# A change to a kernel

A Trainium2 kernel in raw Bass. Each change is traced through the code before it is run; then its result is given, and at the end why.

## The inputs

From the reference program:

~~~python
kernel_name = 'mk_hybrid_d4_jaxref_r8_b51f23'
~~~

The reference program's inputs, by name, type and shape:

~~~text
L0_attn_a_x: float32 [4, 1024, 128]
L0_attn_a_rms_w: float32 [128]
L0_attn_a_in_W: float32 [128, 512]
L0_attn_a_in_b: float32 [512]
L0_attn_a_conv_w: float32 [256, 4]
L0_attn_a_conv_b: float32 [256]
L0_attn_a_A_log: float32 [256, 16]
L0_attn_a_dbc_W: float32 [256, 48]
L0_attn_a_dbc_b: float32 [48]
L0_attn_a_dup_W: float32 [16, 256]
L0_attn_a_dup_b: float32 [256]
L0_attn_a_out_W: float32 [256, 128]
L0_attn_a_out_b: float32 [128]
L0_attn_b_W_attn: float32 [128, 384]
L0_attn_b_W_proj: float32 [128, 128]
L0_ffn_w_up: float32 [512, 128]
L0_ffn_w_down: float32 [128, 512]
L1_attn_a_wq: float32 [128, 128]
L1_attn_a_bq: float32 [128]
L1_attn_a_wk: float32 [128, 128]
L1_attn_a_bk: float32 [128]
L1_attn_a_wv: float32 [128, 128]
L1_attn_a_bv: float32 [128]
L1_attn_a_wo: float32 [128, 128]
L1_attn_a_bo: float32 [128]
L1_attn_b_Wq: float32 [128, 128]
L1_attn_b_bq: float32 [128]
L1_attn_b_Wk: float32 [128, 128]
L1_attn_b_bk: float32 [128]
L1_attn_b_Wv: float32 [128, 128]
L1_attn_b_bv: float32 [128]
L1_attn_b_Wo: float32 [128, 128]
L1_attn_b_bo: float32 [128]
L1_ffn_router_w: float32 [8, 128]
L1_ffn_expert_fc: float32 [8, 128, 512]
L1_ffn_expert_proj: float32 [8, 128, 512]
L2_attn_a_attn_W: float32 [128, 384]
L2_attn_a_attn_b: float32 [384]
L2_attn_a_out_W: float32 [128, 128]
L2_attn_a_out_b: float32 [128]
L2_attn_b_in_proj_w: float32 [800, 128]
L2_attn_b_conv_w: float32 [512, 4]
L2_attn_b_conv_b: float32 [512]
L2_attn_b_dt_bias: float32 [32]
L2_attn_b_A_log: float32 [32]
L2_attn_b_ln_w: float32 [256]
L2_attn_b_out_proj_w: float32 [128, 256]
L2_ffn_W1: float32 [512, 128]
L2_ffn_b1: float32 [512]
L2_ffn_W2: float32 [128, 512]
L2_ffn_b2: float32 [128]
L3_attn_a_Win: float32 [128, 128]
L3_attn_a_b_in: float32 [128]
L3_attn_a_Wg: float32 [128, 128]
L3_attn_a_bg: float32 [128]
L3_attn_a_Wout: float32 [128, 128]
L3_attn_a_bout: float32 [128]
L3_attn_a_convw: float32 [128, 3]
L3_attn_a_convb: float32 [128]
L3_attn_a_A: float32 [128, 16]
L3_attn_a_Wb: float32 [128, 16]
L3_attn_a_bb: float32 [16]
L3_attn_a_Wc: float32 [128, 16]
L3_attn_a_bc: float32 [16]
L3_attn_a_Wdt: float32 [128, 128]
L3_attn_a_bdt: float32 [128]
L3_attn_b_Wq: float32 [128, 64]
L3_attn_b_Wk: float32 [128, 16]
L3_attn_b_Wv: float32 [128, 32]
L3_attn_b_Wp: float32 [128, 128]
L3_attn_b_bp: float32 [128]
L3_ffn_w1_w: float32 [512, 128]
L3_ffn_w1_s: float32 [512]
L3_ffn_w2_w: float32 [512, 128]
L3_ffn_w2_s: float32 [512]
L3_ffn_h1_w: float32 [512, 512]
L3_ffn_h1_s: float32 [512]
L3_ffn_h2_w: float32 [512, 512]
L3_ffn_h2_s: float32 [512]
L3_ffn_w3_w: float32 [128, 512]
L3_ffn_w3_s: float32 [128]
~~~

## The kernel

This version passes the check below. Parts that the changes do not touch are left out, as marked.

~~~python
from contextlib import ExitStack, contextmanager
import numpy as np
import concourse.bass as bass
from concourse import mybir
ALU = mybir.AluOpType
ACT = mybir.ActivationFunctionType
AX = mybir.AxisListType
F32 = mybir.dt.float32
BF16 = mybir.dt.bfloat16
ds = bass.ds
LAYERS = list(range(16))
P = 128
B, S, D = 4, 1024, 128
T = B * S
NT = 512
TILES = T // NT
# ... lines 17 to 21 left out
def stage(nc, tag):
    with ExitStack() as ctx:
        sems = []
        def sb(name, shape, dt=F32):
            return ctx.enter_context(nc.sbuf_tensor(f"{tag}_{name}", shape, dt))
        def ps(name, shape):
            return ctx.enter_context(nc.psum_tensor(f"{tag}_ps_{name}", shape, F32))
        def sem(name):
            s = nc.alloc_semaphore(f"{tag}_{name}")
            sems.append(s)
            return s
# ... lines 33 to 35 left out
class Net:
    def __init__(self, nc, ctx, dram):
        self.nc, self.dram = nc, dram
        sb = lambda n, s, d=F32: ctx.enter_context(nc.sbuf_tensor(n, s, d))
        self.x = sb("x_res", [P, T])
        self.xn = sb("x_norm", [P, T])
        self.ident = sb("ident", [P, P])
        self.center = sb("center", [P, P])
        self.ones = sb("ones_over_1", [P, P])
        self.mean = sb("ones_over_d", [P, P])
        self.identb = sb("ident_bf16", [P, P], BF16)
        self.cols = sb("const_cols", [P, 8])
        self.ln_eps = self.cols[:, 0:1]
        self.rms_eps = self.cols[:, 1:2]
        self.one = self.cols[:, 2:3]
        self.zero = self.cols[:, 3:4]
        self.rms_floor = self.cols[:, 4:5]
# ... lines 53 to 59 stand in the diff
                sp.dma_start(net.x[:, :], net.dram["x"]).then_inc(loaded, 16)
                sp.dma_start(net.ident[:, :], net.dram["ident"]).then_inc(loaded, 16)
                sp.wait_ge(loaded, 32)
            @block.vector
            def _(dve):
                for j, v in enumerate((LN_EPS, RMS_EPS, 1.0, 0.0, RMS_FLOOR)):
                    nc.vector.memset(net.cols[:, j:j + 1], v)
                nc.vector.memset(net.ones[:, :], 1.0)
                nc.vector.memset(net.mean[:, :], 1.0 / D)
                dve.wait_ge(loaded, 32)
# ... lines 70 to 80 left out
def layer_norm(net, tag, rms=None, loads=()):
    nc = net.nc
    x, xn = net.x, net.xn
    R = 4
    with stage(nc, tag) as (sb, ps, sem):
# ... lines 86 to 90 left out
        ms = sb("mean_square", [P, R, NT]) if rms else None
        root = sb("root", [P, R, NT]) if rms else None
# ... lines 93 to 95 left out
        xn_ready, ms_ready, log_ready, root_ready, logr_ready, fac_ready = (sem(n) for n in (
            "xn", "ms", "log_ms", "root", "log_root", "factor"))
        loaded = sem("loaded")
        with nc.Block() as block:
            @block.sync
            def _(sp):
                for to, source in loads:
                    sp.dma_start(to, source).then_inc(loaded, 16)
                if loads:
                    sp.wait_ge(loaded, 16 * len(loads))
# ... lines 106 to 118 left out
            def _(act):
# ... lines 120 to 128 left out
                def inverse_root(t):
                    act.wait_ge(ln_ready, t + 1)
                    if t >= R:
                        act.wait_ge(ms_ready if rms else xn_ready, t - R + 1)
                    nc.scalar.activation(rstd[:, t % R, :], lnv[:, t % R, :], ACT.Exp, scale=-0.5).then_inc(rstd_ready, 1)
# ... lines 134 to 138 left out
                def root_ms(t):
                    act.wait_ge(log_ready, t + 1)
                    nc.scalar.activation(root[:, t % R, :], root[:, t % R, :], ACT.Exp, scale=0.5).then_inc(root_ready, 1)
# ... lines 142 to 145 left out
                def factor(t):
                    act.wait_ge(logr_ready if rms[0] == "div" else log_ready, t + 1)
                    nc.scalar.activation(rms[2][:, t * NT:(t + 1) * NT], root[:, t % R, :], ACT.Exp,
                                         scale=-1.0 if rms[0] == "div" else -0.5).then_inc(fac_ready, 1)
# ... lines 150 to 158 left out
            def _(dve):
                for t in range(TILES):
# ... lines 161 to 175 left out
                    nc.vector.tensor_scalar(ms[:, t % R, :], ms[:, t % R, :], 1e-19 if rms[0] == "div" else rms[1], None,
                                            ALU.max if rms[0] == "div" else ALU.add).then_inc(ms_ready, 1)
def ternary_ffn(net, tag, wup, wdn, rms_in, floor, b1=None, b2=None):
    nc, x, xn = net.nc, net.x, net.xn
    FC = 4
    NW = P * FC * P
    with stage(nc, tag) as (sb, ps, sem):
        w = [sb("w_up", [P, FC * P]), sb("w_down", [P, FC * P])]
        bias = sb("biases", [P, 8])
        fac = sb("rms_factor", [P, T]) if rms_in else None
# ... lines 186 to 201 left out
        py = ps("down_acc", [P, 2, NT])
        pm = ps("ms_acc", [P, NT])
        abs_ready, wsum_ready, w_ready, chain = (sem(n) for n in (
            "abs_ready", "wsum_ready", "w_ready", "chain"))
# ... lines 206 to 209 left out
        with nc.Block() as block:
# ... lines 211 to 240 left out
            def _(act):
# ... lines 242 to 255 left out
                if rms_in:
# ... lines 257 to 259 left out
                    for k, (func, more) in enumerate(steps):
                        for q in range(4):
                            if k == 0:
                                act.wait_ge(x_ready, TILES + 4 * (q + 1))
# ... lines 264 to 268 left out
            def _(dve):
# ... lines 270 to 298 left out
                if rms_in:
                    with dve.Fori(0, TILES) as i:
                        tok = ds(i * NT, NT)
                        nc.vector.tensor_tensor(xn[:, tok], xn[:, tok], fac[:, tok], ALU.mult).then_inc(x_ready, 1)
                with dve.Fori(0, TILES // 2) as i:
                    for p in range(2):
                        tok = ds((2 * i + p) * NT, NT)
                        if rms_in:
# ... lines 307 to 316 left out
                            nc.vector.tensor_copy(y[:, tok], py[:, p, :]).then_inc(x_ready, 1)
                            nc.vector.tensor_scalar(msq[:, tok], pm[:, :], 1.0 / (FC * P), 1e-19,
                                                    ALU.mult, ALU.max).then_inc(x_ready, 1)
                            dve.wait_ge(x_ready, TILES + (2 * i + p) * 2 + 2)
                        else:
                            dve.wait_ge(dn_ready, 2 * i + p + 1)
                            nc.vector.scalar_tensor_tensor(x[:, tok], py[:, p, :], bias[:, 4:5], x[:, tok],
# ... lines 324 to 333 left out
                        part = slice(q * 2 * NT, (q + 1) * 2 * NT)
                        dve.wait_ge(tail_b, q + 1)
                        nc.vector.tensor_tensor(x[:, part], x[:, part], y[:, part], ALU.add)
HEADS = 16
GROUPS = B * HEADS // 4
KT = S // P
PAIRS = ((0, 0), (0, 1), (0, 2), (1, 0), (1, 1), (2, 0))
AHEAD = 24
# ... lines 342 to 350 stand in the diff
    sums = nc.dram_tensor(f"{tag}_sums", (4 * GROUPS, S), F32, kind="Internal").ap()
    rsums = nc.dram_tensor(f"{tag}_rsums", (4 * GROUPS, S), F32, kind="Internal").ap()
    with ExitStack() as ctx:
        v = ctx.enter_context(nc.sbuf_tensor(f"{tag}_v", [P, GROUPS, KT, 4, 9], F32))
# ... lines 355 to 361 stand in the diff
    R = HEADS * dq
    with stage(nc, tag + "_proj") as (sb, ps, sem):
        ws = [sb(f"w{n}", [P, P]) for n in range(4 if rope else 2)]
        wv = sb("wv", [P, P])
        bcol = sb("bias_cols", [P, 4])
        bv = sb("bias_v", [P, P])
        tab = sb("cos_sin", [P, 2, S]) if rope else None
        t1, t2 = sb("t1", [P, 2, 2, NT]), sb("t2", [P, 2, 2, NT])
# ... lines 370 to 377 left out
        part = sb("parts", [P, 2, 3, T], BF16)
# ... lines 379 to 381 left out
        val, hi, rest, mid, low, made, stored, t_free = (sem(n) for n in (
            "value", "hi", "rest", "mid", "low", "made", "stored", "t_free"))
        NW = len(ws)
        with nc.Block() as block:
            @block.sync
            def _(sp):
                for b in range(B):
# ... lines 389 to 391 left out
                    for j, n in enumerate("qk"):
                        for slot in range(6):
                            sp.dma_start(parts[n].rearrange("(b h s d) t -> b s h d t", b=B, s=6, d=dq)[b, slot],
                                         part[0:R, j, PAIRS[slot][j], b * S:(b + 1) * S]).then_inc(stored, 16)
                sp.wait_ge(stored, 16 * 12 * B)
            @block.tensor
            def _(pe):
                with pe.Fori(0, TILES) as i:
                    for j in range(2):
                        pe.wait_ge(mm_free, 2 * i + j + 1)
                        for m in range(j, NW, 2):
                            mm = nc.tensor.matmul(pq[:, m, :], ws[m][:, :], xn[:, ds(i * NT, NT)],
# ... lines 404 to 413 left out
            def _(dve):
# ... lines 415 to 418 left out
                with dve.Fori(0, B) as b:
                    for h in range(2):
                        for j in range(2):
# ... lines 422 to 424 left out
                            if rope:
                                nc.vector.scalar_tensor_tensor(t1[0:R, j, h, :], pq[0:R, j, :], bcol[0:R, j:j + 1],
                                                               tab[0:R, 0, h * NT:(h + 1) * NT], ALU.add, ALU.mult)
                                nc.vector.scalar_tensor_tensor(t2[0:R, j, h, :], pq[0:R, 2 + j, :], bcol[0:R, 2 + j:3 + j],
                                                               tab[0:R, 1, h * NT:(h + 1) * NT], ALU.add, ALU.mult
                                                               ).then_inc(made, 1)
                                dve.wait_ge(made, n + 1)
# ... lines 432 to 453 left out
            def _(act):
                def first(b, m):
# ... lines 456 to 464 left out
                with act.Fori(0, B) as b:
                    for m in range(4):
                        first(b, m)
# ... lines 468 to 471 left out
            def _(pool):
                pool.sem_inc(t_free, 4)
                for rows in (qs[2], ks[2]):
# ... lines 475 to 480 left out
                def third(b, m):
                    h, j = m // 2, m % 2
                    tok = ds(b * S + h * NT, NT)
                    pool.wait_ge(mid, 4 * b + m + 1)
                    nc.gpsimd.tensor_tensor(part[0:R, j, 2, tok], t1[0:R, j, h, :], part[0:R, j, 1, tok],
                                            ALU.subtract).then_inc(low, 1)
                with pool.Fori(0, B) as b:
                    for m in range(4):
                        remain(b, m)
                        if m:
                            third(b, m - 1)
                            pool.wait_ge(low, 4 * b + m)
                            pool.sem_inc(t_free, 1)
# ... lines 494 to 503 stand in the diff
        pt = sb("probs", [P, 2, 4, S])
        pw = sb("probs_decayed", [P, 2, 4, DECAY_SPAN]) if decay else None
        dtab = sb("decay", [P, DECAY_SPAN]) if decay else None
        ones9 = sb("ones9", [P, 9]) if decay else None
        maskq = sb("mask_q_rows", [P, P], BF16)
        maskk = sb("mask_k_rows", [P, P], BF16)
        mx = sb("chunk_max", [P, 4, 12])
        nm = sb("neg_max", [P, 4, 8])
# ... lines 512 to 523 left out
        def load_stack(sp, n, u):
            for n_, dst in (("q", qs[u]), ("k", ks[u])):
                src = parts[n_][ds(n * 24 * dq, 24 * dq), :].rearrange("(j r) t -> r j t", j=4)
                sp.dma_start(dst[0:6 * dq, :, :], src).then_inc(stack_in[u], 16)
            sp.dma_start(qs[u][r0:r0 + 3, :, :], dram["zero_rows"]).then_inc(stack_in[u], 16)
            if alibi:
                sp.dma_start(qs[u][6 * dq:r0, :, :], dram["alibi_q"][ds(n * 9, 9)]).then_inc(stack_in[u], 16)
        NST = 16 * (3 + (1 if alibi else 0))
        CIN = 16 * (5 + (3 if alibi else 0) + (2 if decay else 0))
        PV0 = 2 * KT + 1
        with nc.Block() as block:
            order = [(qt, j, c) for qt in range(KT) for j in range(4) for c in range(1 if qt < 4 else 2)]
            P1_COST = [min(NT, (qt + 1) * P - c * NT) + 60 for qt, j, c in order] + [TURN_COST]
            P1_ALL = sum(P1_COST)
            P2_COST = lambda kt: S - kt * P + 180
            P2_ALL = 4 * sum(P2_COST(kt) for kt in range(KT))
            @block.sync
            def _(sp):
                sp.dma_start(maskq[:, :], dram["mask_q"]).then_inc(c_in, 16)
                sp.dma_start(maskk[:, :], dram["mask_k"]).then_inc(c_in, 16)
                if decay:
                    sp.dma_start(dtab[:, :], dram["decay"]).then_inc(c_in, 16)
                    sp.dma_start(ones9[:, :], dram["ones9"]).then_inc(c_in, 16)
                for u in range(3):
                    sp.dma_start(ks[u][r0:r0 + 3, :, :], dram["ones_rows"]).then_inc(c_in, 16)
                    if alibi:
                        sp.dma_start(ks[u][6 * dq:r0, :, :], dram["alibi_k"]).then_inc(c_in, 16)
# ... lines 551 to 564 left out
                def one(n, u, load=True, nxt=True):
                    if nxt:
                        max_rows(n + 1, (u + 1) % 3)
                    sp.wait_ge(pv_done, KT * (n + 1) + PV0)
# ... lines 569 to 578 left out
            def p1_chunk(pe, n, u, k):
                qt, j, c = order[k]
# ... lines 581 to 673 left out
            def _(act):
                nc.scalar.preload_act_table_set("natural_log_exp_and_others")
                act.sem_inc(b_free, 2)
                def one(n):
                    for kt in range(KT):
                        for j in range(4):
# ... lines 680 to 682 left out
                            nc.scalar.activation(pt[:, kt % 2, j, kt * P:S], pb[j % 2][:, kt * P:S], ACT.Exp,
                                                 scale=scale).then_inc(b_free, 1)
# ... lines 685 to 708 left out
            def _(dve):
# ... lines 710 to 713 left out
                def p1_max(n, chunks):
                    for k in chunks:
                        qt, j, c = order[k]
# ... lines 717 to 757 left out
def attn_output(net, tag, w, out_bias, heads_out, sums, rsums):
    nc, x, dram = net.nc, net.x, net.dram
    with stage(nc, tag + "_out") as (sb, ps, sem):
# ... lines 761 to 764 left out
        py = ps("proj", [P, 2, NT])
# ... lines 766 to 768 left out
        with nc.Block() as block:
# ... lines 770 to 786 left out
            def _(dve):
# ... lines 788 to 791 left out
                def add(t):
                    tok = slice(t * NT, (t + 1) * NT)
# ... lines 794 to 821 left out
def experts_ffn(net, tag, w):
    nc, x, xn, dram = net.nc, net.x, net.xn, net.dram
    NTOK = T // P
    with stage(nc, tag) as (sb, ps, sem):
# ... lines 826 to 877 left out
        py = ps("down", [P, NT])
# ... lines 879 to 881 left out
        with nc.Block() as block:
# ... lines 883 to 929 left out
            def _(dve):
# ... lines 931 to 939 left out
                with dve.Fori(0, TILES) as i:
# ... lines 941 to 952 left out
                    tok = ds(i * NT, NT)
                    nc.vector.tensor_tensor(x[:, tok], py[:, :], x[:, tok], ALU.add).then_inc(y_free, 1)
def gated_ffn(net, tag):
    nc, x, xn, dram = net.nc, net.x, net.xn, net.dram
    with stage(nc, tag) as (sb, ps, sem):
# ... lines 958 to 965 left out
        with stage(nc, tag + "_gate") as (sb2, ps2, sem2):
            sg = sb2("silu", [P, 2, NT])
            pg = ps2("gate_up", [P, 2, 2, NT])
            ready, silu, done = sem2("ready"), sem2("silu"), sem2("done")
            with nc.Block() as block:
# ... lines 971 to 980 left out
                def _(act):
                    nc.scalar.preload_act_table_set("silu_and_others")
                    with act.Fori(0, TILES) as i:
                        for k in range(HC):
                            act.wait_ge(ready, HC * i + k + 1)
                            act.wait_ge(done, HC * i + k + 1)
                            nc.scalar.activation(sg[:, k % 2, :], pg[:, k % 2, 0, :], ACT.Silu,
                                                 scale=sc[:, k:k + 1]).then_inc(silu, 1)
                @block.vector
                def _(dve):
                    dve.sem_inc(done, 2)
                    with dve.Fori(0, TILES) as i:
                        for k in range(HC):
                            dve.wait_ge(silu, HC * i + k + 1)
# ... lines 995 to 999 left out
        py = ps("out", [P, 2, NT])
        h_ready, h_done, y_ready, y_free = (sem(n) for n in ("hidden", "gelu", "y", "y_free"))
        with nc.Block() as block:
            @block.tensor
            def _(pe):
                def layer(i, p, m):
                    for k in range(HC):
# ... lines 1007 to 1014 left out
                        mm.then_inc(h_ready, 1)
# ... lines 1016 to 1027 left out
            def _(act):
                act.sem_inc(h_done, 4)
                with act.Fori(0, TILES // 2) as i:
                    for m in range(2):
                        for p in range(2):
                            for k in range(HC):
                                n = 16 * i + 8 * m + 4 * p + k
                                act.wait_ge(h_ready, n + 1)
                                if m and k == 0:
                                    act.wait_ge(y_ready, 2 * i + p + 1)
                                nc.scalar.activation(g[m][:, p, k, :], ph[:, k, :], ACT.Gelu,
                                                     scale=sc[:, 8 + 4 * m + k:9 + 4 * m + k]).then_inc(h_done, 1)
            @block.vector
            def _(dve):
                dve.sem_inc(y_free, 2)
                dve.sem_inc(y_ready, 2)
                with dve.Fori(0, TILES // 2) as i:
                    for p in range(2):
                        tok = ds((2 * i + p) * NT, NT)
                        dve.wait_ge(y_ready, 2 * i + p + 3)
                        nc.vector.scalar_tensor_tensor(x[:, tok], py[:, p, :], sc[:, 16:17], x[:, tok],
                                                       ALU.mult, ALU.add).then_inc(y_free, 1)
NS = 16
def selective_ssm(net, tag, w, H, taps, left, rms, low_rank, a_is_log, residual):
    nc, x, xn, dram = net.nc, net.x, net.xn, net.dram
    PADDED = S + taps - 1
    with stage(nc, tag) as (sb, ps, sem):
        gate = sb("gate", [P, H, T])
        xs = sb("xs", [P, H, T])
        cols = sb("cols", [P, 64])
        bin_, cvb, dtb, dbb, rmsw, bout = (cols[:, a:b] for a, b in ((0, 4), (4, 6), (6, 8), (8, 9), (9, 10), (10, 11)))
        cvw = cols[:, 16:16 + H * taps].rearrange("p (h k) -> p h k", h=H)
# ... lines 1060 to 1062 left out
        w_out = sb("w_out", [P, H, P])
        spread = sb("spread", [P, 32, P], BF16)
        loaded = sem("loaded")
        with ExitStack() as fctx:
            fac = fctx.enter_context(nc.sbuf_tensor(f"{tag}_rms_factor", [P, T], F32)) if rms else None
            layer_norm(net, tag + "_ln", ("rsqrt", RMS_EPS, fac) if rms else None)
            ssm_input(net, tag, w, H, taps, left, rms, fac, gate, xs, cols, bin_, cvb, rmsw, cvw, acol, w_dbc, w_dt,
                      w_out, spread, loaded, PADDED)
        delta = sb("delta", [P, H, T])
        bcp = sb("bc_parts", [P, T], BF16)
        ssm_delta(net, tag, H, low_rank, a_is_log, xs, delta, bcp, dtb, dbb, acol, w_dbc, w_dt)
        ssm_scan(net, tag, H, xs, delta, bcp, acol, spread)
        ssm_output(net, tag, H, xs, gate, w_out, bout, residual)
def ssm_input(net, tag, w, H, taps, left, rms, fac, gate, xs, cols, bin_, cvb, rmsw, cvw, acol, w_dbc, w_dt, w_out,
              spread, loaded, PADDED):
    nc, x, xn, dram = net.nc, net.x, net.xn, net.dram
    with stage(nc, tag + "_in") as (sb, ps, sem):
        win = sb("w_in", [P, 2 * H * P])
        xp = sb("padded", [P, H, B, PADDED])
# ... lines 1082 to 1089 stand in the diff
            def _(sp):
                for t, n in ((win, "win"), (cols, "cols")):
                    sp.dma_start(t[:, :], dram[w + n]).then_inc(loaded, 16)
                for t, n in ((acol, "a"), (w_dbc, "dbc"), (w_dt, "dt"), (w_out, "out")):
                    sp.dma_start(t[:, :, :], dram[w + n]).then_inc(loaded, 16)
                sp.dma_start(spread[:, :, :], dram["bc_spread"]).then_inc(loaded, 16)
            @block.tensor
            def _(pe):
                pe.wait_ge(loaded, 112)
                with pe.Fori(0, TILES // 2) as i:
                    for p in range(2):
                        tok = ds((2 * i + p) * NT, NT)
                        if rms:
                            pe.wait_ge(h_ready, 2 * i + p + 1)
                        for m in range(M):
                            n = (2 * i + p) * M + m
                            pe.wait_ge(p_free, n + 1)
                            nc.tensor.matmul(pp[:, (p * M + m) % 4, :], win[:, m * P:(m + 1) * P],
                                             hh[:, p, :] if rms else xn[:, tok], start=True, stop=True
                                             ).then_inc(p_ready, 1)
            @block.scalar
            def _(act):
                act.wait_ge(loaded, 112)
# ... lines 1113 to 1119 stand in the diff
                            act.wait_ge(p_ready, (2 * b + p) * M + m + 1)
                            src = pp[:, (p * M + m) % 4, :]
                            if m < H:
                                dst = xp[:, m, ds(b, 1), left + p * NT:left + (p + 1) * NT].rearrange("p o t -> p (o t)")
                                nc.scalar.activation(dst, src, ACT.Identity, bias=bin_[:, m:m + 1]).then_inc(p_free, 1)
# ... lines 1125 to 1134 stand in the diff
                if taps - 1 - left:
                    nc.vector.memset(xp[:, :, :, left + S:PADDED], 0.0).then_inc(pads, 1)
                dve.wait_ge(pads, 2 if taps - 1 - left else 1)
# ... lines 1138 to 1151 stand in the diff
                        for k in range(taps):
                            src = xp[:, h, ds(b, 1), k:k + S].rearrange("p o t -> p (o t)")
                            last = k == taps - 1
                            dst = cv[:, 1 if last else 0, h, :]
                            if k == 0:
                                a = nc.vector.tensor_scalar(dst, src, cvw[:, h, 0:1], cvb[:, h:h + 1], ALU.mult, ALU.add)
                            else:
                                dve.wait_ge(chain, (H * b + h) * (taps - 1) + k + 1)
# ... lines 1160 to 1165 stand in the diff
        z = sb("dbc", [P, 2, NT])
        hi = sb("hi", [P, 2, NT], BF16)
        mid = sb("mid", [P, 2, NT], BF16)
        rest = sb("rest", [P, 2, NT])
        ab = sb("softplus", [P, 2, H, 3, NT])
        mx = sb("before_softplus", [P, 2, H, NT])
        pz = ps("dbc", [P, 2, NT])
        pd = ps("delta", [P, 2, H, NT])
# ... lines 1174 to 1178 left out
        with nc.Block() as block:
            @block.tensor
            def _(pe):
                with pe.Fori(0, TILES // 2) as i:
                    for p in range(2):
                        pe.wait_ge(z_done, 2 * i + p + 1)
                        for h in range(H):
                            mm = nc.tensor.matmul(pz[:, p, :], w_dbc[:, h, :], xs[:, h, ds((2 * i + p) * NT, NT)],
                                                  start=(h == 0), stop=(h == H - 1))
                        mm.then_inc(z_ready, 1)
                    for p in range(2):
# ... lines 1190 to 1192 left out
                        for h in range(H):
                            src = z[:, p, :] if low_rank else xs[:, h, ds((2 * i + p) * NT, NT)]
# ... lines 1195 to 1197 left out
            def _(act):
# ... lines 1199 to 1204 left out
                with act.Fori(0, TILES // 2) as i:
# ... lines 1206 to 1220 left out
                    for p in range(2):
# ... lines 1222 to 1226 left out
                        nc.scalar.activation(ab[:, p, :, 1, :], ab[:, p, :, 0, :], ACT.Exp, scale=-1.0).then_inc(exp_done, 1)
# ... lines 1228 to 1265 left out
            def _(pool):
                with pool.Fori(0, TILES // 2) as i:
                    for p in range(2):
                        t = 2 * i + p
                        tok = ds(t * NT, NT)
                        pool.wait_ge(delta_done, t + 3)
                        nc.gpsimd.tensor_tensor(xs[:, :, tok], xs[:, :, tok], delta[:, :, tok], ALU.mult)
def ssm_scan(net, tag, H, xs, delta, bcp, acol, spread):
    nc = net.nc
    R, RS = 2, 4
    NC = 3 - H
    with stage(nc, tag + "_scan") as (sb, ps, sem):
        decay = sb("decay", [P, R, S])
# ... lines 1279 to 1284 left out
        b_ready, bs_done, c_ready, hc_done, y_done, y_out, a_done, bx_done, scanned, paced = (
            sem(n) for n in ("b_rows", "b_copied", "c_rows", "states_c", "summed", "y_out", "decay", "bx", "scanned",
                             "paced"))
        with nc.Block() as block:
# ... lines 1289 to 1327 left out
            def _(act):
# ... lines 1329 to 1335 left out
                with act.Fori(0, B) as b:
                    copy_b(b, 0)
                    for n in range(NS):
# ... lines 1339 to 1341 left out
                        for h in range(H):
# ... lines 1343 to 1345 left out
                            nc.scalar.activation(decay[:, (n * H + h) % R, :], delta[:, h, ds(b * S, S)], ACT.Exp,
                                                 scale=acol[:, h, n:n + 1]).then_inc(a_done, 1)
# ... lines 1348 to 1361 left out
            def _(dve):
# ... lines 1363 to 1379 left out
                with dve.Fori(0, B) as b:
# ... lines 1381 to 1386 left out
                    nc.vector.tensor_copy(xs[:, :, ds(b * S, S)], acc[:, :, :]).then_inc(y_out, 1)
def ssm_output(net, tag, H, y, gate, w_out, bout, residual):
    nc, x, xn = net.nc, net.x, net.xn
    with stage(nc, tag + "_out") as (sb, ps, sem):
        py = ps("proj", [P, 2, NT])
        gated, ready, free, added = sem("gated"), sem("ready"), sem("free"), sem("added")
        with nc.Block() as block:
            @block.gpsimd
            def _(pool):
                with pool.Fori(0, TILES) as i:
                    tok = ds(i * NT, NT)
                    nc.gpsimd.tensor_tensor(y[:, :, tok], y[:, :, tok], gate[:, :, tok], ALU.mult).then_inc(gated, 1)
            @block.tensor
            def _(pe):
                with pe.Fori(0, TILES // 2) as i:
                    for p in range(2):
                        pe.wait_ge(gated, 2 * i + p + 1)
                        pe.wait_ge(free, 2 * i + p + 1)
                        for h in range(H):
                            mm = nc.tensor.matmul(py[:, p, :], w_out[:, h, :], y[:, h, ds((2 * i + p) * NT, NT)],
# ... lines 1407 to 1409 left out
            def _(dve):
                if residual:
                    nc.vector.tensor_tensor(x[:, :], x[:, :], xn[:, :], ALU.add).then_inc(added, 1)
                    dve.wait_ge(added, 1)
                dve.sem_inc(free, 2)
                with dve.Fori(0, TILES // 2) as i:
                    for p in range(2):
                        tok = ds((2 * i + p) * NT, NT)
                        dve.wait_ge(ready, 2 * i + p + 1)
                        nc.vector.scalar_tensor_tensor(x[:, tok], py[:, p, :], bout[:, 0:1], x[:, tok],
                                                       ALU.add, ALU.add).then_inc(free, 1)
SSD_HEADS, SSD_P = 32, 8
UNITS = T // P
CPS = S // P
def ssd(net, tag):
    nc, x, xn, dram = net.nc, net.x, net.xn, net.dram
    taps, DI = 4, 2 * P
    PADDED = S + taps - 1
    layer_norm(net, tag + "_ln")
    with stage(nc, tag) as (sb, ps, sem):
        xbc = sb("xbc", [P, 4, B, PADDED])
        zs = sb("gate", [P, UNITS, DI])
        dt = sb("dt", [P, UNITS, SSD_HEADS])
        e_cs = sb("exp_cs", [P, UNITS, SSD_HEADS])
        e_out = sb("exp_rest", [P, UNITS, SSD_HEADS])
# ... lines 1435 to 1445 stand in the diff
        wz = sb("w_z_dt", [P, DI + SSD_HEADS])
        cvw = sb("conv_w", [P, 4, taps + 1])
        dtb = sb("dt_bias", [P, SSD_HEADS])
        lnw = sb("ln_w", [P, DI])
        cv = sb("conv", [P, 2, 2, S])
        pp = ps("proj", [P, 4, NT])
        pz = ps("z", [P, 2, NT])
        loaded, p_ready, p_free, z_ready, z_free, conv, xs_done, chain, pads = (sem(n) for n in (
            "loaded", "proj", "proj_free", "z", "z_free", "conv", "xs", "chain", "pads"))
        with nc.Block() as block:
            @block.sync
            def _(sp):
                for t, n in ((w, "w"), (wz, "wz")):
                    sp.dma_start(t[:, :], dram["d2_" + n]).then_inc(loaded, 16)
                sp.dma_start(cvw[:, :, :], dram["d2_conv"]).then_inc(loaded, 16)
                sp.dma_start(w_out[:, :, :], dram["d2_out"]).then_inc(loaded, 16)
                sp.dma_start(dtb[:, :], dram["d2_dtb"].to_broadcast((P, SSD_HEADS))).then_inc(loaded, 16)
                sp.dma_start(lnw[:, :], dram["d2_lnw"].to_broadcast((P, DI))).then_inc(loaded, 16)
            @block.tensor
            def _(pe):
                pe.wait_ge(loaded, 96)
                for b in range(B):
                    for p in range(2):
                        for m in range(4):
                            if b or p:
                                pe.wait_ge(p_free, 4 * (2 * b + p - 1) + m + 1)
                            nc.tensor.matmul(pp[:, m, :], w[:, m * P:(m + 1) * P],
                                             xn[:, b * S + p * NT:b * S + (p + 1) * NT],
                                             start=True, stop=True).then_inc(p_ready, 1)
                    for u in range(b * CPS, (b + 1) * CPS):
                        if u >= 2:
                            pe.wait_ge(z_free, u - 1)
                        nc.tensor.matmul(pz[:, u % 2, 0:DI + SSD_HEADS], xn[:, u * P:(u + 1) * P], wz[:, :],
                                         start=True, stop=True).then_inc(z_ready, 1)
            @block.scalar
            def _(act):
                nc.scalar.preload_act_table_set("silu_and_others")
                act.wait_ge(loaded, 96)
                for b in range(B + 1):
                    if b < B:
                        act.wait_ge(pads, 1)
                        for p in range(2):
                            for m in range(4):
                                act.wait_ge(p_ready, 8 * b + 4 * p + m + 1)
                                nc.scalar.activation(xbc[:, m, b, 3 + p * NT:3 + (p + 1) * NT], pp[:, m, :],
                                                     ACT.Copy).then_inc(p_free, 1)
                        for u in range(b * CPS, (b + 1) * CPS):
                            act.wait_ge(z_ready, u + 1)
                            nc.scalar.activation(zs[:, u, :], pz[:, u % 2, 0:DI], ACT.Silu)
                            nc.scalar.activation(dt[:, u, :], pz[:, u % 2, DI:DI + SSD_HEADS], ACT.Copy).then_inc(z_free, 1)
                    if b:
                        for m in range(4):
                            act.wait_ge(conv, 4 * (b - 1) + m + 1)
                            nc.scalar.activation(xbc[:, m, b - 1, 0:S], cv[:, 1, m % 2, :], ACT.Silu).then_inc(xs_done, 1)
            @block.vector
            def _(dve):
                nc.vector.memset(xbc[:, :, :, 0:taps - 1], 0.0).then_inc(pads, 1)
                dve.sem_inc(xs_done, 2)
                dve.wait_ge(loaded, 96)
                with dve.Fori(0, B) as b:
                    for m in range(4):
                        dve.wait_ge(p_free, 8 * b + 8)
                        dve.wait_ge(xs_done, 4 * b + m + 1)
                        for k in range(taps):
# ... lines 1510 to 1515 left out
                            else:
                                dve.wait_ge(chain, (4 * b + m) * (taps - 1) + k)
                                a = nc.vector.scalar_tensor_tensor(dst, src, cvw[:, m, k:k + 1], cv[:, 0, m % 2, :],
                                                                   ALU.mult, ALU.add)
                            a.then_inc(conv if last else chain, 1)
            @block.gpsimd
            def _(pool):
                pool.wait_ge(loaded, 96)
# ... lines 1524 to 1527 left out
def ssd_steps(net, tag, dt, e_cs, e_out, e_all, csp):
    nc, dram = net.nc, net.dram
    W = UNITS * SSD_HEADS
    flat = lambda t: t[:, :, :].rearrange("p u h -> p (u h)")
    with stage(nc, tag + "_dt") as (sb, ps, sem):
# ... lines 1533 to 1541 left out
        loaded, c, pe_done, turned, taken = (sem(n) for n in ("loaded", "chain", "products", "turned", "taken"))
        part = sem("parts")
        with nc.Block() as block:
            @block.sync
            def _(sp):
                sp.dma_start(tri[:, :], dram["triangle"]).then_inc(loaded, 16)
                sp.dma_start(last[:, :], dram["last_row"]).then_inc(loaded, 16)
                sp.dma_start(arow[:, 0, :], dram["d2_alog"].to_broadcast((P, SSD_HEADS))).then_inc(loaded, 16)
            @block.scalar
            def _(act):
                nc.scalar.preload_act_table_set("natural_log_exp_and_others")
                act.wait_ge(loaded, 48)
                nc.scalar.activation(t1[:, :], flat(dt), ACT.Abs).then_inc(c, 1)
                act.wait_ge(c, 1)
                nc.scalar.activation(t2[:, :], t1[:, :], ACT.Exp, scale=-1.0).then_inc(c, 1)
# ... lines 1557 to 1564 left out
            def _(dve):
# ... lines 1566 to 1579 left out
                for m in range(TILES):
                    tok = slice(m * NT, (m + 1) * NT)
# ... lines 1582 to 1594 left out
                first = lambda t: t[:, :, :].rearrange("p (b c) h -> p b c h", b=B)[:, :, 0, :]
# ... lines 1596 to 1616 left out
def ssd_chunks(net, tag, xbc, dt, e_cs, e_out, e_all, csp, DI):
    nc, dram = net.nc, net.dram
    HG = 8
    NG = SSD_HEADS // HG
    wide = lambda t: t.to_broadcast((P, SSD_HEADS, SSD_P))
    with stage(nc, tag + "_chunks") as (sb, ps, sem):
# ... lines 1623 to 1630 left out
        dec = sb("decay", [P, 2, HG, P])
# ... lines 1632 to 1636 left out
        py, po, pst = ps("y_diag", [P, NT]), ps("y_off", [P, NT]), ps("state", [P, NT])
        loaded, staged, g_ready, g_taken, l_ready, l_done, m_done = (sem(n) for n in (
# ... lines 1639 to 1641 left out
        with nc.Block() as block:
# ... lines 1643 to 1665 left out
            def _(pe):
# ... lines 1667 to 1685 left out
                def first(u, p):
# ... lines 1687 to 1689 left out
                def one(u, b, c, p, more):
                    def values(g):
# ... lines 1692 to 1694 left out
                        for h in range(HG):
                            hh = g * HG + h
# ... lines 1697 to 1729 left out
            def _(dve):
# ... lines 1731 to 1737 left out
                def take(u, p):
                    tok = pg[:, P:P + DI].rearrange("p (h e) -> p h e", e=SSD_P)
                    dve.wait_ge(g_ready, u + 1)
                    nc.vector.tensor_copy(gs[:, p, 0, :], pg[:, 0:P]).then_inc(g_taken, 1)
                    nc.vector.tensor_tensor(xd[:, p, :, :], tok, wide(v(dt, u)), ALU.mult).then_inc(g_taken, 1)
                    nc.vector.tensor_copy(bt[:, p, :], pg[:, P + DI:P + DI + P]).then_inc(g_taken, 1)
                    dve.wait_ge(g_taken, 4 * u + 4)
                    nc.vector.tensor_tensor(xe[:, p, :, :], xd[:, p, :, :], wide(v(e_out, u)), ALU.mult).then_inc(g_taken, 1)
# ... lines 1746 to 1774 left out
def ssd_output(net, tag, xbc, zs, w_out, DI):
    nc, x = net.nc, net.x
    with stage(nc, tag + "_out") as (sb, ps, sem):
# ... lines 1778 to 1781 left out
        py = ps("turned", [P, 2, 2, NT])
        po = ps("proj", [P, 2, NT])
        c, normed, turned, copied, ready, done = (sem(n) for n in (
            "chain", "normed", "turned", "copied", "ready", "done"))
        with nc.Block() as block:
# ... lines 1787 to 1821 left out
            def _(act):
                nc.scalar.preload_act_table_set("natural_log_exp_and_others")
                def root(b):
                    act.wait_ge(c, 9 * b + 5)
                    nc.scalar.activation(st[:, 3, :, :], st[:, 2, :, :], ACT.Ln, bias=net.ln_eps,
                                         scale=1.0 / DI).then_inc(c, 1)
# ... lines 1828 to 1859 left out
def build(nc, dram, out):
    with ExitStack() as ctx:
        net = Net(nc, ctx, dram)
        load_consts(net)
        for l in LAYERS:
# ... lines 1865 to 1888 left out
            if l == 14:
                attention(net, "l14", {m: f"b3_{m}" for m in ("wq", "wk", "wv", "wo", "bo")}, 4, 0.5,
                          alibi=True, out_bias=True)
# ... lines 1892 to 1964 left out
def ssm_layouts(i):
# ... lines 1966 to 1988 left out
    out = {
        "s0_win": g("in_W"), "s0_a": g("A_log").reshape(2, P, NS).transpose(1, 0, 2),
        "s0_cols": cols(2, 4, bin=g("in_b"), cvb=g("conv_b"), dtb=g("dup_b"), dbb=triple(b[16:], b[:16]),
                        rms=g("rms_w"), bout=g("out_b"), cvw=g("conv_w")),
# ... lines 1993 to 2003 left out
def ssd_layouts(i):
    g = lambda n: i["L2_attn_b_" + n]
    w = g("in_proj_w").T
    conv = np.concatenate([g("conv_w"), g("conv_b")[:, None]], 1).reshape(4, P, 5).transpose(1, 0, 2)
# ... lines 2008 to 2024 left out
def kernel(**inputs):
# ... lines 2026 to 2029 left out
    dram = {n: nc.dram_tensor(n + "_dram", a.shape, mybir.dt.from_np(a.dtype), kind="ExternalInput").ap()
# ... lines 2031 to 2035 left out
~~~

## The check

Each version is built for the chip and then run in the instruction-level simulator with its race detector on. The run must end, and the outputs must be finite and agree with the reference within bounds. A version can fail by a data race, a semaphore race, a deadlock, NaN or inf, wrong values, a read of memory that it has not written, or a refusal by the build. The simulator fills memory that was never written with NaN and refuses most reads of bytes that still belong to an earlier tile.

## Change 1, to the kernel above

~~~diff
--- before.py
+++ after.py
@@ -53,7 +53,7 @@
 def load_consts(net):
     nc = net.nc
     with stage(nc, "init") as (sb, ps, sem):
-        loaded, made = sem("loaded"), sem("made")
+        loaded = sem("loaded")
         with nc.Block() as block:
             @block.sync
             def _(sp):
@@ -342,9 +342,7 @@
 TURN_COST = 1200
 DECAY_SPAN = 384
 def attention(net, tag, w, dq, scale, rope=False, alibi=False, decay=False, bias=False, out_bias=False):
-    nc, x, xn, dram = net.nc, net.x, net.xn, net.dram
-    R = HEADS * dq
-    GR = 4 * dq
+    nc = net.nc
     r0 = 6 * dq + (9 if alibi else 0)
     parts = {n: nc.dram_tensor(f"{tag}_{n}_rows", (B * HEADS * 6 * dq, S), BF16, kind="Internal").ap() for n in "qk"}
     heads_out = nc.dram_tensor(f"{tag}_heads_out", (B * P, S), F32, kind="Internal").ap()
@@ -355,7 +353,7 @@
         qs, ks = ([ctx.enter_context(nc.sbuf_tensor(f"{tag}_{n}_rows_sb{u}", [P, 4, S], BF16)) for u in range(3)]
                   for n in "qk")
         attn_project(net, tag, w, dq, rope, bias, decay, parts, v, qs, ks)
-        attn_core(net, tag, w, dq, r0, scale, alibi, decay, parts, v, qs, ks, heads_out, sums)
+        attn_core(net, tag, dq, r0, scale, alibi, decay, parts, v, qs, ks, heads_out, sums)
     attn_output(net, tag, w, out_bias, heads_out, sums, rsums)
 def attn_project(net, tag, w, dq, rope, bias, decay, parts, v, qs, ks):
     nc, xn, dram = net.nc, net.xn, net.dram
@@ -494,10 +492,8 @@
                     third(b, 3)
                     pool.wait_ge(low, 4 * b + 4)
                     pool.sem_inc(t_free, 1)
-def attn_core(net, tag, w, dq, r0, scale, alibi, decay, parts, v, qs, ks, heads_out, sums):
+def attn_core(net, tag, dq, r0, scale, alibi, decay, parts, v, qs, ks, heads_out, sums):
     nc, dram = net.nc, net.dram
-    GR = 4 * dq
-    first = [(qt, 0, min(qt + 1, 4) * P) for qt in range(KT)]
     P1 = 4 * 12
     with stage(nc, tag + "_core") as (sb, ps, sem):
         vs = [sb(f"v_group{u}", [P, KT, 4, 9]) for u in range(3)]
@@ -1082,8 +1078,8 @@
         hh = sb("rms_normed", [P, 2, NT])
         cv = sb("conv", [P, 2, 2, S])
         pp = ps("proj", [P, 4, NT])
-        h_ready, p_ready, p_free, padded, conv, xs_done, chain, pads = (sem(n) for n in (
-            "h", "proj", "proj_free", "padded", "conv", "xs", "chain", "pads"))
+        h_ready, p_ready, p_free, conv, xs_done, chain, pads = (sem(n) for n in (
+            "h", "proj", "proj_free", "conv", "xs", "chain", "pads"))
         M = 2 * H
         with nc.Block() as block:
             @block.sync
@@ -1113,7 +1109,7 @@
                 act.wait_ge(chain, 1)
                 act.sem_inc(p_free, 4)
                 nc.scalar.preload_act_table_set("silu_and_others")
-                with act.Fori(0, B) as b:
+                def take(b):
                     for p in range(2):
                         tok = ds((2 * b + p) * NT, NT)
                         for m in range(M):
@@ -1125,10 +1121,15 @@
                             else:
                                 nc.scalar.activation(gate[:, m - H, tok], src, ACT.Silu,
                                                      bias=bin_[:, m:m + 1]).then_inc(p_free, 1)
-                with act.Fori(0, B) as b:
+                def silu(b):
                     for h in range(H):
                         act.wait_ge(conv, H * b + h + 1)
                         nc.scalar.activation(xs[:, h, ds(b * S, S)], cv[:, 1, h, :], ACT.Silu).then_inc(xs_done, 1)
+                take(0)
+                with act.Fori(0, B - 1) as b:
+                    take(b + 1)
+                    silu(b)
+                silu(B - 1)
             @block.vector
             def _(dve):
                 nc.vector.memset(xp[:, :, :, 0:left], 0.0).then_inc(pads, 1)
@@ -1138,14 +1139,13 @@
                 dve.sem_inc(xs_done, H)
                 dve.wait_ge(loaded, 112)
                 dve.sem_inc(chain, 1)
-                if rms:
-                    with dve.Fori(0, TILES // 2) as i:
-                        for p in range(2):
-                            tok = ds((2 * i + p) * NT, NT)
-                            dve.wait_ge(p_free, (2 * i + p) * M + 1)
-                            nc.vector.scalar_tensor_tensor(hh[:, p, :], xn[:, tok], rmsw[:, 0:1], fac[:, tok],
-                                                           ALU.mult, ALU.mult).then_inc(h_ready, 1)
-                with dve.Fori(0, B) as b:
+                def normed(b):
+                    for p in range(2):
+                        tok = ds((2 * b + p) * NT, NT)
+                        dve.wait_ge(p_free, (2 * b + p) * M + 1)
+                        nc.vector.scalar_tensor_tensor(hh[:, p, :], xn[:, tok], rmsw[:, 0:1], fac[:, tok],
+                                                       ALU.mult, ALU.mult).then_inc(h_ready, 1)
+                def convolve(b):
                     for h in range(H):
                         dve.wait_ge(p_free, 4 + (2 * b + 2) * M)
                         dve.wait_ge(xs_done, H * b + h + 1)
@@ -1160,6 +1160,13 @@
                                 a = nc.vector.scalar_tensor_tensor(dst, src, cvw[:, h, k:k + 1], cv[:, 0, h, :],
                                                                    ALU.mult, ALU.add)
                             a.then_inc(conv if last else chain, 1)
+                if rms:
+                    normed(0)
+                with dve.Fori(0, B - 1) as b:
+                    if rms:
+                        normed(b + 1)
+                    convolve(b)
+                convolve(B - 1)
 def ssm_delta(net, tag, H, low_rank, a_is_log, xs, delta, bcp, dtb, dbb, acol, w_dbc, w_dt):
     nc = net.nc
     with stage(nc, tag + "_dt") as (sb, ps, sem):
@@ -1435,11 +1442,11 @@
         e_all = sb("exp_chunk", [P, UNITS, SSD_HEADS])
         csp = sb("cs_parts", [P, T], BF16)
         w_out = sb("w_out", [P, 2, P])
-        ssd_input(net, tag, xbc, zs, dt, w_out, PADDED, taps, DI)
+        ssd_input(net, tag, xbc, zs, dt, w_out, taps, DI)
         ssd_steps(net, tag, dt, e_cs, e_out, e_all, csp)
         ssd_chunks(net, tag, xbc, dt, e_cs, e_out, e_all, csp, DI)
         ssd_output(net, tag, xbc, zs, w_out, DI)
-def ssd_input(net, tag, xbc, zs, dt, w_out, PADDED, taps, DI):
+def ssd_input(net, tag, xbc, zs, dt, w_out, taps, DI):
     nc, xn, dram = net.nc, net.xn, net.dram
     with stage(nc, tag + "_in") as (sb, ps, sem):
         w = sb("w_xbc", [P, 4 * P])
~~~

### Trace

1. Hunks in order.
 - `load_consts`: semaphore `made` dropped, `loaded` kept.
 - `attention`: locals `x, xn, dram, R, GR` dropped; the `attn_core` call loses argument `w`.
 - `attn_core`: parameter `w` and locals `GR`, `first` dropped.
 - `ssm_input` header: semaphore `padded` dropped from both the target tuple and the name tuple (8 to 7 each).
 - `ssm_input` scalar block: two `Fori(0, B)` loops become `take(0)`, `Fori(0, B - 1)` of `take(b + 1); silu(b)`, then `silu(B - 1)`. Touches `pp`, `xp`, `gate`, `cv`, `xs`, `p_ready`, `p_free`, `conv`, `xs_done`.
 - `ssm_input` vector block: the `hh` loop and the convolution loop become `normed(0)`, `Fori(0, B - 1)` of `normed(b + 1); convolve(b)`, then `convolve(B - 1)`. list: Touches `hh`, `xn`, `fac`, `xp`, `cv`, `h_ready`, `p_free`, `chain`, `conv`, `xs_done`.
 - `ssd_input`: argument `PADDED` dropped at call and definition.

2. Removed names. In `attention`, every line after the header is printed or in the diff: `nc.dram_tensor`, the `sbuf_tensor` calls and three calls. None uses `x, xn, dram, R, GR`; `R = HEADS * dq` of `attn_project` is its own. `attn_core` keeps `dram`; its printed lines use `order`, not `first` or `GR`, and no `w`. Call and definition agree at 13 arguments each. `padded` appears in no line of `ssm_input`, whose body is wholly printed; `sb("padded", ...)` is only a string. `ssd_input` lines printed use `taps` and `DI`, not `PADDED`. Uses of `made` in lines 70 to 80, and of dropped names in the left-out parts of `attn_core` and `ssd_input`, cannot be seen; nothing printed shows one.

3. Counts for `rms` with H = 2, so M = 4. B = 4, TILES = 8. `p_free` starts with `act.sem_inc(p_free, 4)`, and each activation of `take` adds 1: 12 after `take(0)`, 20 after `take(1)`, 28 and 36 after the others. PE matmul n waits `p_free >= n + 1` and fills bank n % 4 of `pp`, so the activation of n - 4 has completed. That order of activations is the same as in the old loop: `take(b)` for b = 0, 1, 2, 3 covers tiles 0 to 7 once each. The `p_ready` wait `(2 * b + p) * M + m + 1` with b replaced by b + 1 gives 9 for the first activation of `take(1)`, which is matmul index 8. Correct.

4. Can the two engines now wait on each other? DVE order: normed(0), normed(1), conv(0), normed(2), conv(1), normed(3), conv(2), conv(3). ACT order: take(0), take(1), silu(0), take(2), silu(1), take(3), silu(2), silu(3).
 - normed(0): tile 0 needs `p_free >= 1`, given by the initial 4. Tile 1 needs 5, one activation of tile 0, whose matmul needs `h_ready >= 1`. Runs.
 - normed(1): tile 2 needs 9, five activations, index 4 in take(0). Tile 3 needs 13, index 8, first of take(1), whose matmul needs `h_ready >= 3`, just given. Runs.
 - conv(0): needs `p_free >= 12` and `xs_done >= 1, 2`; the initial `sem_inc(xs_done, H)` gives 2. Runs without silu.
 - ACT finishes take(1) since h_ready reaches 4, then silu(0) waits `conv >= 1, 2`, given by conv(0).
 
5. Middle trip. normed(2): tile 4 needs 17, index 12, tile 3 within take(1), which does not depend on silu(0). Tile 5 needs 21, index 16, first of take(2); ACT reaches it after silu(0), which needs only conv(0), already issued earlier on DVE. conv(1) needs `p_free >= 20` (take(1)) and `xs_done >= 3, 4`, given by silu(0). silu(1) waits `conv >= 3, 4` from conv(1), and ACT reaches it after take(2), whose last tile needs h_ready 6 from normed(2). No cycle.

6. Last trip, Fori b = 2. normed(3): tile 6 needs 25, index 20, tile 5 in take(2); tile 7 needs 29, index 24, first of take(3), after silu(1), which needs conv(1). conv(2) waits 28 and `xs_done >= 5, 6`. Tail conv(3) waits `4 + 8 * 4 = 36`, the exact total, and `xs_done >= 7, 8`; the initial 2 plus silu(0) to silu(2) give 8. silu(3) waits `conv >= 7, 8`. All counts are reachable.

7. Without `rms`, DVE has only conv and PE has no `h_ready` wait. With M = 2, conv(0) waits `4 + 4 = 8`, take(0) gives 4 + 4. conv(3) waits 20, total 4 + 16 = 20. With M = 4 the numbers of steps 4 to 6 hold. ACT can block at silu(0), but conv(0) needs only take(0). PE then stalls on `p_free`, which is harmless.

8. Is `hh[:, p, :]` overwritten while PE still reads it? Tile t waits `p_free >= 4t + 1`, so at least 4t - 3 activations are done, hence matmuls 0 to 4t - 4 at least. Tile t - 2 used matmuls up to 4(t - 1) - 1 = 4t - 5. Ordered. This arithmetic needs M = 4; the printed rms layout `s0` reshapes A_log to 2 blocks, which is H = 2, and the wait itself is not altered.

9. Overlap: `take(b + 1)` writes `xp` while `convolve(b)` reads it. The write is at `xp[:, m, ds(b + 1, 1), left + p*NT : ...]`, the read at `ds(b, 1), k:k + S` with k + S at most S + taps - 1 = PADDED. The window never leaves sequence b, so the bytes are disjoint. The conv's own inputs are fenced by `p_free >= 4 + (2b + 2)M`, both tiles of b. ACT is a strict FIFO by the Trainium skill's page on ScalarE and TensorE queue depths, and the increments are attached to activations, so the count means completion. Pads are waited by DVE before it gives `chain` 1, which ACT waits before any write.

10. `cv`. `cv[:, 1, h, :]` for b is written after `xs_done >= H*b + h + 1`, meaning silu(b - 1, h) has finished reading. `cv[:, 0, h, :]` is rewritten at k = 0 of b; its last reader was the final tap of b - 1, whose `conv` increment preceded that silu. The Vector page says a same-engine read after write is unsafe without a wait; each tap waits `chain >= (H*b + h)(taps - 1) + k + 1`: first pair k = 1 waits 2 = initial 1 plus k = 0. The new `normed` op between convolutions increments only `h_ready`, so the chain count is undisturbed. `fac` and `xn` are only read there, and `hh` is not read by DVE.

11. `chain` could be met by a different increment for `act.wait_ge(chain, 1)`? The first tap waits for `p_free >= 4 + 2M`, which ACT raises only after that wait passed. So only `sem_inc(chain, 1)` meets it. Closed.

12. `xs` written by silu(b) and `gate` by take(b + 1): separate tensors, each slice written once, and no reader inside this block. Activation tables: Identity and Silu already shared the loop under `silu_and_others`; the ScalarE page says filler functions such as identity are in every set. Mixed use adds no load need.

13. Building: `take(0)`, `silu(B - 1)` and `convolve(B - 1)` pass Python ints to `ds`, and `rearrange("p o t -> p (o t)")` sees a width of 1 as before. `b + 1` inside `2 * b + p` is affine, like the printed `max_rows(n + 1, ...)`. The helpers' names (`take`, `silu`, `normed`, `convolve`) shadow no semaphore (`conv` differs).

14. Weighing: no fault follows from the printed lines. The riskiest access is the convolution of sequence b reading `xp` while ACT fills b + 1, closed by `ds(b, 1)` against `ds(b + 1, 1)` and the wait `4 + (2 * b + 2) * M`. The only remaining doubt is a use of a dropped name in a left-out line. The forecast is a pass.

Verdict before the run: it passes the check (chance of passing: 93 in 100).

### Result

The version passed the check.

## Why change 1 passed

A near version deadlocked:

~~~text
DeadlockException: Deadlock detected!
simulate(): machine quiescent with 5 timeline(s) still parked — deadlock:
  Core 0: ACT waits for DVE, DVE waits for ACT.
  The program has branches, so an instruction said to be still to come may never run.
  Core 0: ACT is stuck at I-34545 (FusedRegOps, just before kernel.py:1127): l0_in_conv (Sem104) is 0 and must be >= 1. DVE I-617 (TensorScalarPtr, kernel.py:1161) would add 1, but comes 18 instructions after I-34550, where DVE is stuck; 1 more instruction would add to it.
[cut]
~~~

From that version to this one:

~~~diff
--- before.py
+++ after.py
@@ -1140,12 +1140,11 @@
                 dve.wait_ge(loaded, 112)
                 dve.sem_inc(chain, 1)
-                if rms:
-                    with dve.Fori(0, TILES // 2) as i:
-                        for p in range(2):
-                            tok = ds((2 * i + p) * NT, NT)
-                            dve.wait_ge(p_free, (2 * i + p) * M + 1)
-                            nc.vector.scalar_tensor_tensor(hh[:, p, :], xn[:, tok], rmsw[:, 0:1], fac[:, tok],
-                                                           ALU.mult, ALU.mult).then_inc(h_ready, 1)
-                with dve.Fori(0, B) as b:
+                def normed(b):
+                    for p in range(2):
+                        tok = ds((2 * b + p) * NT, NT)
+                        dve.wait_ge(p_free, (2 * b + p) * M + 1)
+                        nc.vector.scalar_tensor_tensor(hh[:, p, :], xn[:, tok], rmsw[:, 0:1], fac[:, tok],
+                                                       ALU.mult, ALU.mult).then_inc(h_ready, 1)
+                def convolve(b):
                     for h in range(H):
                         dve.wait_ge(p_free, 4 + (2 * b + 2) * M)
@@ -1162,4 +1161,11 @@
                                                                    ALU.mult, ALU.add)
                             a.then_inc(conv if last else chain, 1)
+                if rms:
+                    normed(0)
+                with dve.Fori(0, B - 1) as b:
+                    if rms:
+                        normed(b + 1)
+                    convolve(b)
+                convolve(B - 1)
 def ssm_delta(net, tag, H, low_rank, a_is_log, xs, delta, bcp, dtb, dbb, acol, w_dbc, w_dt):
     nc = net.nc
~~~

The risky place is the ring between ACT and DVE in `ssm_input`. ACT now runs `take(b + 1)` and then `silu(b)`, so the third `take` comes only after `silu(0)`, which waits `act.wait_ge(conv, H * b + h + 1)`.

The near version had this ACT order, but DVE still normalised all eight tiles before any convolution. With M = 4, `p_free` is 4 + 16 = 20 after two takes. The `hh` write of tile 5 waits `(2 * 2 + 1) * 4 + 1` = 21, which needs the third take. ACT sits at `conv` 0 with 1 needed, and DVE never reaches the convolution. The message prints exactly that ACT wait and places I-617, which would add to `conv`, 18 instructions after I-34550, where DVE is stuck. The DVE wait itself is cut, so tile 5's `p_free` wait is likely rather than named.

`normed(b + 1)` followed by `convolve(b)` breaks the ring. `convolve(0)` needs `p_free` 12, which `take(0)` gives, and it comes before tile 5's wait. In the kernel before the change ACT ran every take before any silu, and that protected the long DVE loop.

The deciding rule comes from the code: each engine runs its own stream in order, so a wait must not stand ahead of the work that feeds it.

On a chip. No chip run of this version is shown, and a pass in the simulator leaves that open.

The trace in hindsight. The forecast was right. Steps 4 to 6 decided it: they set out both engine orders and found that tile 5's wait of 21 needs `take(2)`, "ACT reaches it after silu(0), which needs only conv(0), already issued earlier on DVE". That is the ring the near version closes. The recount gives the same values: `p_free` 12, 20, 28, 36, with waits 17, 21, 25, 29 for tiles 4 to 7, and `xs_done` 8 before the last convolution.

The pass settles step 2's doubt about dropped names in left-out lines, and bears out step 13's claim that `b + 1` builds. The `hh` and `xp` overlap arguments of steps 8 and 9 agree with the race detector. Step 2 rested partly on left-out lines and said so.

To carry over. When one engine's two loops are merged into a skewed loop, list the partner engine's order too, and check for each wait that the increments it needs do not sit behind a wait on work the partner has yet to reach.
